# A change to a kernel

A Trainium2 kernel in raw Bass. Each change is traced through the code before it is run; then its result is given, and at the end why.

## The inputs

From the reference program:

~~~python
kernel_name = 'mk_adaln_d1_jaxref_r4_3e8f2e'
~~~

The reference program's inputs, by name, type and shape:

~~~text
L0_attn_x: float32 [4, 512, 512]
L0_attn_Wxproj: float32 [257, 512]
L0_attn_Winproj: float32 [128, 512]
L0_attn_Woutproj: float32 [512, 128]
L0_attn_conv_w: float32 [512, 1, 4]
L0_attn_conv_b: float32 [512]
L0_attn_A_log: float32 [128]
L0_attn_D: float32 [512]
L0_ffn_w_router: float32 [2, 512]
L0_ffn_w_fc: float32 [2, 2048, 512]
L0_ffn_w_proj: float32 [2, 512, 2048]
L0_c: float32 [4, 512]
L0_wmod: float32 [512, 3072]
~~~

## The kernel

This version passes the check below. Parts that the changes do not touch are left out, as marked.

~~~python
import concourse.bass as bass
from concourse import mybir
import numpy as np
from contextlib import ExitStack
F32 = mybir.dt.float32
F32R = mybir.dt.float32r
I32 = mybir.dt.int32
U32 = mybir.dt.uint32
ALU = mybir.AluOpType
ACT = mybir.ActivationFunctionType
P = 128
NB = 4
L = 512
DM = 512
S = 128
TAPS = 4
PAD = TAPS - 1
HID = 2048
NE = 2
TOK = NB * L
KT = DM // P
TJ = L // P
TILE = 256
SUB = TILE // P
NT = TOK // TILE + 1
ROWS = NT * TILE
HB = 256
NHB = HID // HB
HM = HB // P
CH = 8
ROW = DM + 8
XRING = 3
FIRST = 2
RING = 4
MODW = 3 * DM + 8
EPS = 1e-5
NO_TOKEN = 2 * TOK - 1
class Steps:
    def __init__(self, eng, sem):
        self.eng, self.sem, self.n = eng, sem, 0
    def mark(self, ins):
        ins.then_inc(self.sem, 1)
        self.n += 1
        return self.n
    def settle(self):
        self.eng.wait_ge(self.sem, self.n)
    def link(self, ins):
        self.mark(ins)
        self.settle()
def wait(eng, sem, count):
    if isinstance(count, int) and count <= 0:
        return
    eng.wait_ge(sem, count)
def build(nc, x, cT, wmod, wx, win, wout, conv_w, conv_b, A_log, Dvec, w_router, wffn, out):
    with ExitStack() as ctx:
        base = (nc.sbuf_base + 63) // 64 * 64
        def at(name, shape, dt, offset):
            return nc.alloc_sbuf_tensor_at(name, shape, dt, offset=base + offset)
        def sem(name):
            return ctx.enter_context(nc.semaphore(name))
        def psum(name):
            return ctx.enter_context(nc.psum_tensor(name, [P, 512], F32))
        CHB = CH * 512 * 4
# ... lines 64 to 66 left out
        XSB = KT * ROWS * 4
        o_acc = o_xs + 2 * XSB
        AB = HM * TILE * 4
# ... lines 70 to 89 left out
        def take(name, shape, dt=F32):
            o = cur[0]
            cur[0] += (int(np.prod(shape[1:])) * 4 + 31) // 32 * 32
            assert cur[0] <= o_const, cur[0] - o_const
            return at(name, shape, dt, o)
        x_in = take("x_in", [P, XRING, TJ, DM])
        u = take("u", [P, L])
# ... lines 97 to 101 left out
        Bu = take("Bu", [P, L])
        hs = take("hs", [P, L])
        hT = take("hT", [P, KT, L + PAD])
        o_xc = cur[0]
        xc = take("xc", [P, 2, KT, L])
        diag = take("diag", [P, NB, KT, P])
        woutg = take("woutg", [P, NB, DM])
        o_bc = cur[0]
        assert o_bc + (NB - 1) * MODW * 4 >= o_acc + FIRST * SUB * DM * 4
        bc = take("bc", [P, NB, MODW])
        wx_sb = take("wx_sb", [P, KT, 2 * S + 1])
# ... lines 113 to 124 left out
        def const(name, shape, dt=F32):
            o = cur[0]
            cur[0] += (int(np.prod(shape[1:])) * 4 + 31) // 32 * 32
            assert cur[0] <= top, cur[0] - top
            return at(name, shape, dt, o)
        ident = const("ident", [P, P])
        before = const("before", [P, P])
# ... lines 132 to 182 left out
        bank = [psum(f"bank{i}") for i in range(8)]
        pT = bank[0:2]
        pB, pC, pD, pX = bank[2:6]
        pR = bank[6:8]
        hP = bank[0:2]
        yP = bank[2:4]
        xP = bank[4:6]
        ga_dram = nc.dram_tensor("ga_rows", [NB, DM], F32, kind="Internal").ap()
        gb_dram = nc.dram_tensor("gb_rows", [NB, DM], F32, kind="Internal").ap()
        mod_dram = nc.dram_tensor("mod_rows", [NB, MODW], F32, kind="Internal").ap()
        rows_dram = nc.dram_tensor("sorted_tokens", [ROWS, DM], F32, kind="Internal").ap()
        res_dram = nc.dram_tensor("sorted_residuals", [ROWS, ROW], F32, kind="Internal").ap()
# ... lines 195 to 217 left out
        s_mm = sem("mod_row_done")
        s_mr = sem("mod_row_ready")
        s_g5 = sem("gb_row_copied")
        s_wdb = sem("delta_weights_ready")
        s_Dga = sem("D_ga_ready")
        s_diag = sem("diagonals_ready")
        s_wd = sem("router_difference_ready")
        s_wg = sem("out_weights_ready")
# ... lines 226 to 234 left out
        s_zT = sem("zT_done")
        s_hT = sem("hT_ready")
        s_y0 = sem("last_tap_ready")
        s_cv = sem("conv_done")
# ... lines 239 to 244 left out
        s_lw = sem("log_ready")
        s_dl = sem("delta_ready")
        s_dA = sem("decay_ready")
        s_bu = sem("Bu_ready")
        s_hm = sem("state_ready")
        s_y = sem("mixer_output_done")
        s_x2 = sem("x2_ready")
        s_ve2 = sem("expert_stats_ready")
        s_l2 = sem("expert_ln_step")
# ... lines 254 to 265 left out
        s_pf = sem("prefix_counts_done")
        s_rk = sem("ranks_ready")
        s_pos = sem("positions_ready")
        s_tid = sem("token_numbers_ready")
        s_n0 = sem("count_ready")
        s_first = sem("early_count_ready")
        s_dve = sem("dve_steps")
        s_xt = sem("sorted_transposed")
        s_xhi = sem("sorted_hi_ready")
        s_xlo = sem("sorted_lo_ready")
        s_whi = sem("weights_hi_ready")
        s_wlo = sem("weights_lo_ready")
        s_h = [sem(f"h_done{m}") for m in range(HM)]
        s_relu = [sem(f"relu_ready{m}") for m in range(HM)]
        s_q = [sem(f"twice_h_ready{m}") for m in range(HM)]
        s_ah = [sem(f"a_hi_ready{m}") for m in range(HM)]
        s_af = [sem(f"a_full_ready{m}") for m in range(HM)]
        s_al2 = [sem(f"a_lo_ready{m}") for m in range(HM)]
        s_yy = [sem(f"y_done{s}") for s in range(SUB)]
        s_au = [sem("a_used0"), s_yy[SUB - 1]]
        s_yu = [sem(f"y_used{s}") for s in range(SUB)]
        s_fin = sem("final_steps")
        s_or = [sem(f"out_row_ready{s}") for s in range(SUB)]
        EARLY = {1: (0, 1, 2), 2: (3, 4, 5), 3: (6, 7)}
        DVE_H2 = (2, 3)
        def h2_by_pool(b):
            return [j for j in range(TJ) if not (b == NB - 1 and j in DVE_H2)]
        def z2_by_act(b):
            return [j for j in range(TJ) if not (b == NB - 1 and j in DVE_H2)]
        def next_rows(t):
            return (t, t + 1) if t == FIRST else (t + 1,) if FIRST < t < NT - 1 else ()
        def split_after(t):
            return range(FIRST) if t == FIRST else (t - 1,) if t > FIRST else ()
        def out_bank(b, j):
            return pT[j % 2] if b == NB - 1 and j >= 2 else pR[j % 2]
        block = ctx.enter_context(nc.Block())
        @block.sync
        def _(sp):
            def load_wmod(n, row):
                sp.dma_start(wm[n][:, :, :], wmod[row]).then_inc(s_wm[n], 16)
            def load_x(b):
                wait(sp, s_x2, TJ * (b - XRING + 1))
                sp.dma_start(x_in[:, b % XRING], x[b]).then_inc(s_x[b], 16)
            def load_rows(tiles):
                for t in tiles:
                    sp.dma_start(sorted_rows[:, SUB * t:SUB * t + SUB],
                                 rows_dram[TILE * t:TILE * t + TILE].rearrange("(s p) d -> p s d", p=P)).then_inc(s_xs[t], 16)
            sp.dma_start(c_sb[:, :], cT).then_inc(s_c, 16)
            load_wmod(0, 1)
            load_x(0)
            load_wmod(1, 0)
            for dst, src in ((cw[:, :, :], conv_w), (cb[:, :], conv_b), (Dv[:, :], Dvec), (Al[:, :], A_log)):
                sp.dma_start(dst, src).then_inc(s_small, 16)
            load_wmod(2, 2)
            for dst, src in ((wx_sb[:, :, :], wx), (win_sb[:, :, :], win), (wout_sb[:, :], wout)):
                sp.dma_start(dst, src).then_inc(s_wt, 16)
            load_x(1)
            load_wmod(3, 4)
            sp.dma_start(wr[:, :, :].rearrange("p e d -> p (e d)"),
                         w_router.rearrange("e d -> (e d)").partition_broadcast(P)).then_inc(s_wr, 16)
            load_x(2)
            load_wmod(4, 3)
            load_wmod(5, 5)
            sp.wait_ge(s_mr, 3)
            sp.dma_start(ga_dram, modrow[:, 2, :]).then_inc(s_md, 16)
            sp.wait_ge(s_md, 16)
            for b in range(NB):
                sp.dma_start(ga_bc[:, b, :], ga_dram[b].partition_broadcast(P)).then_inc(s_gbc, 16)
            load_x(3)
            sp.wait_ge(s_mr, 5)
            sp.dma_start(mod_dram, packed[:, :]).then_inc(s_md, 16)
            sp.wait_ge(s_md, 32)
            for b in range(NB):
                sp.dma_start(bc[:, b, :], mod_dram[b].partition_broadcast(P)).then_inc(s_bc[b], 16)
            sp.wait_ge(s_mr, 6)
            sp.dma_start(gb_dram, modrow[:, 3, :]).then_inc(s_md, 16)
            sp.wait_ge(s_md, 48)
            for i in range(2):
                sp.dma_start(raw[:, 4 * i:4 * i + 4], wffn[0][:, 4 * i:4 * i + 4]).then_inc(s_raw[i], 16)
            sp.wait_ge(s_x2, TJ * NB)
            sp.wait_ge(s_first, 1)
            early_rows = sp.value_load(firstI[0:1, 0:1], min_val=0, max_val=(NB - 1) * L)
            with sp.If(early_rows > FIRST * TILE - 1):
                sp.wait_ge(s_sc1, 16 * (NB - 1) * TJ)
            with sp.Else():
                sp.wait_ge(s_sc1, 16 * (NB * TJ + SUB))
            load_rows(range(FIRST))
            for i in range(2):
                sp.wait_ge(s_whi, 4 * i + 4)
                sp.wait_ge(s_wlo, 4 * i + 4)
                sp.dma_start(raw[:, 4 * i:4 * i + 4], wffn[1, :, 4 * i:4 * i + 4]).then_inc(s_raw[i], 16)
            sp.wait_ge(s_sc1, 16 * (NB * TJ + SUB))
            load_rows(range(FIRST, NT))
            with sp.Fori(2, NHB) as hb:
                for i in range(2):
# ... lines 361 to 372 left out
        def _(pool):
# ... lines 374 to 388 left out
            for b in range(NB):
                pool.tensor_tensor(woutg[:, b, :], wout_sb[:, :], ga_bc[:, b, :], ALU.mult).then_inc(s_wg, 1)
            pool.memset(res[:, :, :, DM:ROW], 0.0).then_inc(s_pad, 1)
            pool.wait_ge(s_pad, 1)
            def low(hb, c):
                pool.wait_ge(s_whi, CH * hb + c + 1)
                pool.tensor_tensor(Wlo[:, hb % 2, c, :], raw[:, c, :], Whi[:, hb % 2, c, :].bitcast(F32),
                                   ALU.subtract).then_inc(s_wlo, 1)
            for b in range(NB):
# ... lines 398 to 409 left out
                for j in range(TJ):
                    if b == NB - 1 and j in DVE_H2:
                        pool.wait_ge(s_h2d, DVE_H2.index(j) + 1)
                    pool.indirect_dma_start(out=rows_dram, out_offset=bass.IndirectOffsetOnAxis(ap=posI[:, j:j + 1], axis=0),
# ... lines 414 to 431 left out
            def gather_gb(t):
                for s in range(SUB):
                    pool.wait_ge(s_rr[t % RING][s], 16 * (t // RING + 1))
                    wait(pool, s_or[s], t - RING + 1)
                    pool.indirect_dma_start(out=gb_row[t % RING][s][:, :], out_offset=None, in_=gb_dram,
                                            in_offset=bass.IndirectOffsetOnAxis(
                                                ap=res_row[t % RING][s][:, DM + 2:DM + 3].bitcast(I32), axis=0)).then_inc(s_gr[t % RING][s], 16)
# ... lines 439 to 441 left out
            for t in range(NT):
                for s in range(SUB):
                    pool.wait_ge(s_or[s], t + 1)
                    pool.indirect_dma_start(out=out, out_offset=bass.IndirectOffsetOnAxis(
                                                ap=res_row[t % RING][s][:, DM + 1:DM + 2].bitcast(I32), axis=0),
                                            in_=acc[:, SUB * t + s, :], in_offset=None, bounds_check=TOK - 1,
                                            oob_is_err=False).then_inc(s_out[t % RING][s], 16)
                if t + RING - 1 < NT:
                    gather_gb(t + RING - 1)
# ... lines 451 to 454 left out
        def _(act):
            def stats1(b):
                act.wait_ge(s_x[b], 16)
                wait(act, s_rs, b)
                act.wait_ge(s_zT, KT * b)
                for j in range(TJ):
                    act.activation(z[:, j, :], x_in[:, b % XRING, j, :], ACT.Identity, scale=-1.0 / DM,
                                   accum_out=nmean[:, j:j + 1]).then_inc(s_nmean, 1)
                for j in range(TJ):
                    act.wait_ge(s_nmean, TJ * (b - 2) + j + 1)
                    act.activation(z[:, j, :], x_in[:, b % XRING, j, :], ACT.Square, bias=nmean[:, j:j + 1],
                                   accum_out=sumsq[:, j:j + 1]).then_inc(s_sumsq, 1)
            def guess1(b):
                if b < 2:
                    act.wait_ge(s_zz, b + 1)
                    act.activation(lnv[:, :], ve[:, :], ACT.Ln).then_inc(s_l0, 1)
                else:
                    act.wait_ge(s_sumsq, TJ * (b - 1))
                    act.activation(lnv[:, :], sumsq[:, :], ACT.Ln, bias=eps_col[:, 0:1], scale=1.0 / DM).then_inc(s_l0, 1)
                act.wait_ge(s_l0, b + 1)
                act.activation(r0[:, :], lnv[:, :], ACT.Exp, scale=-0.5).then_inc(s_r0, 1)
            def normalize1(b):
                act.wait_ge(s_rs, b + 1)
                wait(act, s_zT, KT * b)
                for j in range(TJ):
                    act.activation(z[:, j, :], x_in[:, b % XRING, j, :], ACT.Identity, bias=nm[:, j:j + 1],
                                   scale=rs[:, j:j + 1]).then_inc(s_z, 1)
            def modulate1(b):
                wait(act, s_cv, KT * b)
                wait(act, s_pb, 2 * b)
                for k in range(KT):
                    act.wait_ge(s_zT, KT * b + k + 1)
                    act.activation(hT[:, k, PAD:PAD + L], pT[k % 2][:, :], ACT.Identity,
                                   bias=cols[:, 0, k, b:b + 1], scale=cols[:, 1, k, b:b + 1]).then_inc(s_hT, 1)
                if b >= 2:
                    margin_exp(b - 2)
                wait(act, s_y, TJ * (b - 1))
                for k in range(KT):
                    act.wait_ge(s_hT, KT * b + k + 1)
                    act.activation(xc[:, b % 2, k, :], hT[:, k, PAD:PAD + L], ACT.Identity,
                                   bias=cb[:, k:k + 1], scale=cw[:, k, PAD:TAPS]).then_inc(s_y0, 1)
            def exp_minus_abs(b):
                act.wait_ge(s_pd, b + 1)
                wait(act, s_dl, b)
                act.activation(u[:, :], pD[:, :], ACT.Abs).then_inc(s_ab, 1)
                act.wait_ge(s_ab, b + 1)
                act.activation(u[:, :], u[:, :], ACT.Exp, scale=-1.0).then_inc(s_u, 1)
            def log_part(b):
                act.wait_ge(s_w1, b + 1)
                act.activation(lw[:, :], w1[:, :], ACT.Ln).then_inc(s_lw, 1)
            def decay(b):
                act.wait_ge(s_dl, b + 1)
                wait(act, s_hm, b)
                act.activation(dA[:, :], delta[:, :], ACT.Exp, scale=Acol[:, 0:1]).then_inc(s_dA, 1)
            def guess2(b):
                act.wait_ge(s_ve2, b + 1)
                act.activation(lnv2[:, :], ve2[:, :], ACT.Ln).then_inc(s_l2, 1)
                act.wait_ge(s_l2, b + 1)
                act.activation(r02[:, :], lnv2[:, :], ACT.Exp, scale=-0.5).then_inc(s_r2, 1)
            def normalize2(b):
                act.wait_ge(s_rs2, b + 1)
                wait(act, s_sc1, 16 * TJ * b)
                for j in z2_by_act(b):
                    act.activation(h2[:, j, :], res[:, b % 2, j, 0:DM], ACT.Identity, bias=nm2[:, j:j + 1],
                                   scale=rs2[:, j:j + 1]).then_inc(s_z2, 1)
            def margin_exp(b):
                act.wait_ge(s_al, b + 1)
                act.activation(eal[:, :], al[:, :], ACT.Exp, scale=-1.0).then_inc(s_ea, 1)
            def diagonals(b):
                for k in range(KT):
                    act.activation(diag[:, b, k, :], ident[:, :], ACT.Identity, scale=Dga[:, k, b:b + 1]).then_inc(s_diag, 1)
            def split(hb, c):
                act.activation(Whi[:, hb % 2, c, :], raw[:, c, :], ACT.Copy).then_inc(s_whi, 1)
# ... lines 528 to 547 left out
            for b in range(NB):
                if b + 2 < NB:
                    stats1(b + 2)
                    guess1(b + 2)
                if b + 1 < NB:
                    diagonals(b + 1)
                for c in EARLY.get(b, ()):
                    act.wait_ge(s_raw[c // 4], 16)
                    split(0, c)
                if b + 1 < NB:
                    exp_minus_abs(b + 1)
                    log_part(b + 1)
                if b + 2 < NB:
                    normalize1(b + 2)
                if b + 1 < NB:
                    decay(b + 1)
                guess2(b)
                if b == 0:
                    act.wait_ge(s_wg, NB)
                normalize2(b)
                if b + 2 < NB:
                    modulate1(b + 2)
                else:
                    margin_exp(b)
            def high_rows(t):
                for s in range(SUB * t, SUB * t + SUB):
                    act.wait_ge(s_xt, s + 1)
                    act.activation(XShi[:, :, P * s:P * s + P], xP[s % 2][:, :].rearrange("p (k t) -> p k t", k=KT),
                                   ACT.Copy).then_inc(s_xhi, 1)
            def job(hb, t):
                i = NT * hb + t
                for m in range(HM):
                    act.wait_ge(s_h[m], i + 1)
                    wait(act, s_q[m], i)
                    act.activation(relu_h[:, m, :], hP[m][:, 0:TILE], ACT.Relu).then_inc(s_relu[m], 1)
                for m in range(HM):
                    act.wait_ge(s_q[m], i + 1)
                    wait(act, s_au[m], i)
                    act.activation(ahi[:, m, :], twice_h[:, m, :], ACT.Square, scale=0.5).then_inc(s_ah[m], 1)
                    wait(act, s_al2[m], i)
                    act.activation(a_full[:, m, :], twice_h[:, m, :], ACT.Square, scale=0.5).then_inc(s_af[m], 1)
            for t in range(FIRST):
                high_rows(t)
            for t in range(NT):
                for n in next_rows(t):
                    high_rows(n)
                job(0, t)
                if t == FIRST:
                    act.wait_ge(s_sc2, 16 * (NB * TJ + SUB))
                for c in split_after(t):
                    act.wait_ge(s_raw[c // 4], 32)
                    split(1, c)
            with act.Fori(1, NHB - 1) as hb:
                job(hb, 0)
                act.wait_ge(s_yy[SUB - 1], NT * hb)
                for i in range(2):
                    with act.Fori(4 * i, 4 * i + 4) as c:
                        job(hb, c + 1)
                        act.wait_ge(s_raw[i], 16 * (hb + 2))
                        split(hb + 1, c)
            with act.Fori(0, NT) as t:
                job(NHB - 1, t)
        @block.tensor
        def _(pe):
            def mod_row(r):
                wait(pe, s_mr, r - 1)
                if r >= 4:
                    pe.wait_ge(s_x2, r - 1)
                pe.wait_ge(s_wm[r], 16)
                for k in range(KT):
                    mm = pe.matmul(pR[r % 2][0:NB, :], sc[:, NB * k:NB * k + NB], wm[r][:, k, :],
                                   start=(k == 0), stop=(k == KT - 1))
                mm.then_inc(s_mm, 1)
            def mod_columns(rows):
                for n in rows:
                    for k in range(KT):
                        o = NB * (KT * n + k)
                        mm = pe.transpose(pX[:, o:o + NB], modrow[0:NB, n, P * k:P * k + P], ident[0:NB, 0:NB])
                mm.then_inc(s_mc, 1)
            def transposes1(b, ks=range(KT)):
                for k in ks:
                    wait(pe, s_hT, KT * b + k - 1)
                    for j in range(TJ):
                        if k == 0:
                            pe.wait_ge(s_z, TJ * b + j + 1)
                        mm = pe.transpose(pT[k % 2][:, P * j:P * j + P], z[:, j, P * k:P * k + P], ident[:, :])
                    mm.then_inc(s_zT, 1)
            def delta_product(b):
                wait(pe, s_dl, b)
                for k in range(KT):
                    pe.wait_ge(s_hT, KT * b + k + 1)
                    mm = pe.matmul(pD[:, :], wdb[:, k, :], hT[:, k, PAD:PAD + L], start=(k == 0), stop=(k == KT - 1))
                mm.then_inc(s_pd, 1)
            def B_C_products(b):
                wait(pe, s_hm, b)
                for n, bk in enumerate((pB, pC)):
                    for k in range(KT):
                        mm = pe.matmul(bk[:, :], wx_sb[:, k, S * n:S * n + S], hT[:, k, PAD:PAD + L],
                                       start=(k == 0), stop=(k == KT - 1))
                    mm.then_inc(s_pb, 1)
            def state_product(b):
                for k in range(KT):
                    pe.wait_ge(s_cv, KT * b + k + 1)
                    mm = pe.matmul(pX[:, :], win_sb[:, k, :], xc[:, b % 2, k, :], start=(k == 0), stop=(k == KT - 1))
                mm.then_inc(s_px, 1)
            def mixer_output(b):
                if b == 0:
                    pe.wait_ge(s_mr, 4)
                pe.wait_ge(s_hm, b + 1)
                pe.wait_ge(s_wg, b + 1)
                pe.wait_ge(s_diag, KT * (b + 1))
                for j in range(TJ):
                    if j < 2:
                        wait(pe, s_rk, b)
                    elif b < NB - 1:
                        pe.wait_ge(s_x2, TJ * b + j - 1)
                    else:
                        pe.wait_ge(s_hT, KT * NB)
                    bank_j = out_bank(b, j)
                    tokens = slice(P * j, P * j + P)
                    pe.matmul(bank_j[:, :], hs[:, tokens], woutg[:, b, :], start=True, stop=False)
                    for m in range(KT):
                        mm = pe.matmul(bank_j[:, P * m:P * m + P], xc[:, b % 2, m, tokens], diag[:, b, m, :],
                                       start=False, stop=(m == KT - 1))
                    mm.then_inc(s_y, 1)
            def prefix(b):
                if b == 0:
                    pe.wait_ge(s_g5, 1)
                pe.wait_ge(s_m1, b + 1)
                pe.wait_ge(s_x2, TJ * (b + 1))
                pe.matmul(pR[0][:, 0:TJ], before[:, :], m1[:, :], start=True, stop=True).then_inc(s_pf, 1)
                pe.matmul(pR[1][:, 0:TJ], ones[:, :], m1[:, :], start=True, stop=True).then_inc(s_pf, 1)
            pe.wait_ge(s_silu, 1)
            mod_row(0)
            mod_row(1)
            pe.wait_ge(s_const, 8)
            pe.wait_ge(s_mr, 2)
            mod_columns((0, 1))
            mod_row(2)
            transposes1(0)
            pe.wait_ge(s_wdb, 1)
            delta_product(0)
            B_C_products(0)
            pe.wait_ge(s_mr, 3)
            pe.wait_ge(s_cols, 1)
            mod_columns((2,))
            mod_row(3)
            pe.wait_ge(s_cols, 2)
            state_product(0)
            transposes1(1)
            for b in range(NB):
                mixer_output(b)
                if b + 1 < NB:
                    delta_product(b + 1)
                if b == 0:
                    mod_row(4)
                    mod_row(5)
                if b + 1 < NB:
                    B_C_products(b + 1)
                    state_product(b + 1)
                if b + 2 < NB:
                    transposes1(b + 2, (0, 1))
                prefix(b)
                if b + 2 < NB:
                    transposes1(b + 2, (2, 3))
            def transpose_rows(t):
                for s in range(SUB * t, SUB * t + SUB):
                    pe.wait_ge(s_xs[t], 16)
                    wait(pe, s_xhi, s - 1)
                    wait(pe, s_xlo, s - 1)
                    for k in range(KT):
                        mm = pe.transpose(xP[s % 2][:, P * k:P * k + P], sorted_rows[:, s, P * k:P * k + P], ident[:, :])
                    mm.then_inc(s_xt, 1)
            PARTS = ((0, 0), (0, 1), (1, 0))
            W, XS, A = (Whi, Wlo), (XShi, XSlo), (ahi, alo)
            def fc(par, hb, t):
                i = NT * hb + t
                def body(e):
                    for m in range(HM):
                        n = 0
                        for k in range(KT):
                            for wp, xp in PARTS:
                                o = HB * (k % 2) + P * m
                                mm = pe.matmul(hP[m][:, 0:TILE], W[wp][:, par, 2 * e + k // 2, o:o + P],
                                               XS[xp][:, k, bass.ds(t * TILE, TILE)],
                                               start=(n == 0), stop=(n == 3 * KT - 1))
                                n += 1
                        mm.then_inc(s_h[m], 1)
                for m in range(HM):
                    wait(pe, s_q[m], i)
                with pe.If(n0 > t * TILE):
                    body(0)
                with pe.Else():
                    body(1)
            def proj(par, hb, t):
                i = NT * hb + t
                def body(e, subs):
                    for m in range(HM):
                        for s in range(SUB):
                            if s not in subs:
                                if m == HM - 1:
                                    pe.matmul(yP[s][:, :], ahi[:, m, P * s:P * s + P], Whi[:, par, 4 + 2 * e + m, :],
                                              start=True, stop=True).then_inc(s_yy[s], 1)
                                continue
                            for n, (ap, wp) in enumerate(PARTS):
                                mm = pe.matmul(yP[s][:, :], A[ap][:, m, P * s:P * s + P], W[wp][:, par, 4 + 2 * e + m, :],
                                               start=(m == 0 and n == 0), stop=(m == HM - 1 and n == 2))
                            if m == HM - 1:
                                mm.then_inc(s_yy[s], 1)
                        if m < HM - 1:
                            mm.then_inc(s_au[m], 1)
                for m in range(HM):
                    pe.wait_ge(s_al2[m], i + 1)
                for s in range(SUB):
                    wait(pe, s_yu[s], i)
                with pe.If(n0 > t * TILE):
                    with pe.If(n0 > t * TILE + P):
                        body(0, (0, 1))
                    with pe.Else():
                        body(0, (0,))
                with pe.Else():
                    with pe.If(n0 > t * TILE - P):
                        body(1, (1,))
                    with pe.Else():
                        body(1, (0, 1))
            def fc_weights_ready(hb):
                pe.wait_ge(s_whi, CH * hb + CH // 2)
                pe.wait_ge(s_wlo, CH * hb + CH // 2)
            def proj_weights_ready(hb):
                pe.wait_ge(s_whi, CH * (hb + 1))
                pe.wait_ge(s_wlo, CH * (hb + 1))
            def rest_of_block(par, hb, last=False):
                fc(par, hb, 1)
                proj_weights_ready(hb)
                proj(par, hb, 0)
                with pe.Fori(2, NT) as t:
                    fc(par, hb, t)
                    proj(par, hb, t - 1)
                if not last:
                    fc_weights_ready(hb + 1)
                    fc(1 - par, hb + 1, 0)
                proj(par, hb, NT - 1)
            pe.wait_ge(s_rk, NB)
            for t in range(FIRST):
                transpose_rows(t)
            pe.wait_ge(s_n0, 2)
            n0 = pe.value_load(n0I[0:1, 0:1], min_val=0, max_val=TOK)
            fc_weights_ready(0)
            proj_weights_ready(0)
            for t in range(NT):
                if t == FIRST:
                    proj(0, 0, t - 1)
                for n in next_rows(t):
                    transpose_rows(n)
                pe.wait_ge(s_xhi, SUB * (t + 1))
                pe.wait_ge(s_xlo, SUB * (t + 1))
                fc(0, 0, t)
                if t > 0 and t != FIRST:
                    proj(0, 0, t - 1)
            fc_weights_ready(1)
            fc(1, 1, 0)
            proj(0, 0, NT - 1)
            with pe.Fori(0, NHB // 2 - 1) as pair:
                rest_of_block(1, 2 * pair + 1)
                rest_of_block(0, 2 * pair + 2)
            rest_of_block(1, NHB - 1, last=True)
        @block.vector
        def _(dve):
            own = Steps(dve, s_dve)
            z2_done = {}
            def stats(rows, stt, mvt, vet, done):
                if rows is not None:
                    for j in range(TJ):
                        own.mark(dve.bn_stats(stt[:, j, :], rows(j)))
                own.settle()
                dve.sem_inc(s_pass, 1)
                for j in range(TJ):
                    own.mark(dve.bn_aggr(mvt[:, j, :], stt[:, j, :]))
                own.settle()
                dve.tensor_scalar(vet[:, :], mvt[:, :, 1], EPS, None, ALU.add).then_inc(done, 1)
            def newton1_steps(b):
                def first():
                    dve.wait_ge(s_r0, b + 1)
                    wait(dve, s_z, TJ * b)
                    own.mark(dve.tensor_tensor(tt[:, :], r0[:, :], r0[:, :], ALU.mult))
                    dve.wait_ge(s_sumsq, TJ * (b - 1))
                    own.link(dve.tensor_scalar(ve[:, :], sumsq[:, :], 1.0 / DM, EPS, ALU.mult, ALU.add))
                def second():
                    own.mark(dve.tensor_tensor(tt[:, :], tt[:, :], ve[:, :], ALU.mult))
                def third():
                    own.settle()
                    own.mark(dve.tensor_scalar(tt[:, :], tt[:, :], -0.5, 1.5, ALU.mult, ALU.add))
                def fourth():
                    own.settle()
                    own.link(dve.tensor_tensor(rs[:, :], r0[:, :], tt[:, :], ALU.mult))
                    dve.tensor_tensor(nm[:, :], nmean[:, :], rs[:, :], ALU.mult).then_inc(s_rs, 1)
                return first, second, third, fourth
            def newton(vet, guess, tmp, rst, mvt, nmt, ready):
                own.link(dve.tensor_tensor(tmp[:, :], guess[:, :], guess[:, :], ALU.mult))
                own.link(dve.tensor_tensor(tmp[:, :], tmp[:, :], vet[:, :], ALU.mult))
                own.link(dve.tensor_scalar(tmp[:, :], tmp[:, :], -0.5, 1.5, ALU.mult, ALU.add))
                own.link(dve.tensor_tensor(rst[:, :], guess[:, :], tmp[:, :], ALU.mult))
                dve.scalar_tensor_tensor(nmt[:, :], mvt[:, :, 0], -1.0, rst[:, :], ALU.mult, ALU.mult).then_inc(ready, 1)
            def stats1(b):
                dve.wait_ge(s_x[b], 16)
                wait(dve, s_rs, b)
                stats(lambda j: x_in[:, b % XRING, j, :], st, mv, ve, s_zz)
            def newton1(b):
                dve.wait_ge(s_r0, b + 1)
                dve.wait_ge(s_zz, b + 1)
                wait(dve, s_z, TJ * b)
                newton(ve, r0, tt, rs, mv, nm, s_rs)
            def conv(b, tap, ks, done):
                for k in ks:
                    if tap == 0:
                        dve.wait_ge(s_y0, KT * b + k + 1)
                    else:
                        dve.wait_ge(s_dve, done[k])
                    ins = dve.scalar_tensor_tensor(xc[:, b % 2, k, :], hT[:, k, tap:tap + L],
                                                   cw[:, k, tap:tap + 1], xc[:, b % 2, k, :], ALU.mult, ALU.add)
                    if tap < PAD - 1:
                        done[k] = own.mark(ins)
                    else:
                        ins.then_inc(s_cv, 1)
            def softplus_residue(b):
                dve.wait_ge(s_u, b + 1)
                wait(dve, s_lw, b)
                dve.tensor_scalar(w1[:, :], u[:, :], 1.0, None, ALU.add).then_inc(s_w1, 1)
                dve.wait_ge(s_w1, b + 1)
                own.link(dve.scalar_tensor_tensor(u[:, :], w1[:, :], -1.0, u[:, :], ALU.add, ALU.subtract))
            def softplus(b):
                dve.wait_ge(s_lw, b + 1)
                own.link(dve.tensor_tensor(lw[:, :], lw[:, :], u[:, :], ALU.subtract))
                wait(dve, s_dA, b)
                dve.scalar_tensor_tensor(delta[:, :], pD[:, :], 0.0, lw[:, :], ALU.max, ALU.add).then_inc(s_dl, 1)
            def scan(b):
                p = b - 1
                dve.wait_ge(s_dl, b + 1)
                dve.wait_ge(s_pb, 2 * b + 1)
                own.mark(dve.tensor_tensor(Bu[:, :], delta[:, :], pB[:, :], ALU.mult))
# ... lines 888 to 895 left out
                dve.wait_ge(s_dA, b + 1)
                wait(dve, s_y, TJ * b)
                own.mark(dve.tensor_tensor_scan(hs[:, :], dA[:, :], Bu[:, :], 0.0, ALU.mult, ALU.add))
                if p >= 0:
                    ranks(p)
                own.settle()
                dve.wait_ge(s_pb, 2 * b + 2)
                dve.tensor_tensor(hs[:, :], hs[:, :], pC[:, :], ALU.mult).then_inc(s_hm, 1)
                if p >= 0:
                    positions(p)
                    top_weight(p)
            def residual(b, j):
                dve.wait_ge(s_y, TJ * b + j + 1)
                dve.tensor_tensor(res[:, b % 2, j, 0:DM], out_bank(b, j)[:, :], x_in[:, b % XRING, j, :], ALU.add).then_inc(s_x2, 1)
            def stats2(b):
                dve.wait_ge(s_x2, TJ * (b + 1))
                wait(dve, s_rs2, b)
                rows = lambda j: res[:, b % 2, j, 0:DM]
                if b == NB - 1:
                    own.mark(dve.bn_stats(st2[:, TJ - 1, :], rows(TJ - 1)))
                    rows = None
                stats(rows, st2, mv2, ve2, s_ve2)
            def newton2(b):
                dve.wait_ge(s_r2, b + 1)
                dve.wait_ge(s_ve2, b + 1)
                wait(dve, s_z2, TJ * b)
                newton(ve2, r02, tt2, rs2, mv2, nm2, s_rs2)
            def margins(b):
                dve.wait_ge(s_bc[b], 16)
                for j in range(TJ):
                    if j in z2_by_act(b):
                        dve.wait_ge(s_z2, TJ * b + j + 1)
                    else:
                        dve.wait_ge(s_dve, z2_done[j])
                    dve.tensor_tensor_reduce(junk[:, :], h2[:, j, :], bc[:, b, 2 * DM:3 * DM], 1.0, 0.0, ALU.mult, ALU.add,
# ... lines 931 to 935 left out
            def row_candidates(b):
                dve.wait_ge(s_m1, b + 1)
                own.link(dve.tensor_tensor(pos[:, :], m1[:, :], back[:, TJ * b:TJ * b + TJ], ALU.mult))
                own.mark(dve.tensor_tensor(pos[:, :], pos[:, :], tokF[:, TJ * b:TJ * b + TJ], ALU.add))
            def counts(b):
                dve.wait_ge(s_pf, 2 * b + 2)
                own.mark(dve.tensor_tensor_scan(incl[:, :], ones[:, 0:TJ], pR[1][:, 0:TJ], run[:, 0:1], ALU.mult, ALU.add))
            def ranks(b):
                own.settle()
                own.mark(dve.tensor_copy(run[:, :], incl[:, TJ - 1:TJ]))
                own.link(dve.tensor_tensor(rank[:, :], incl[:, :], pR[1][:, 0:TJ], ALU.subtract))
                dve.tensor_tensor(rank[:, :], rank[:, :], pR[0][:, 0:TJ], ALU.add).then_inc(s_rk, 1)
                if b == NB - 2:
                    own.link(dve.tensor_scalar(firstf[:, :], run[:, :], -1.0, float((NB - 1) * L), ALU.mult, ALU.add))
                    dve.tensor_copy(firstI[:, :], firstf[:, :]).then_inc(s_first, 1)
            def positions(b):
                dve.wait_ge(s_rk, b + 1)
                wait(dve, s_sc1, 16 * TJ * b)
                wait(dve, s_sc2, 16 * TJ * b)
                dve.tensor_tensor(posI[:, :], pos[:, :], rank[:, :], ALU.subtract).then_inc(s_pos, 1)
            def top_weight(b):
                dve.wait_ge(s_ea, b + 1)
                own.link(dve.tensor_scalar(den[:, :], eal[:, :], 1.0, None, ALU.add))
                dve.wait_ge(s_pad, 1)
                dve.reciprocal(res[:, b % 2, :, DM:DM + 1], den[:, :].rearrange("p (j o) -> p j o", o=1)).then_inc(s_tw, 1)
            def clamp(g, sg, ab, signal):
                own.link(dve.tensor_scalar(sg, g, 0.0, 2.0, ALU.is_ge, ALU.mult))
                own.link(dve.scalar_tensor_tensor(ab, g, -1.0, g, ALU.mult, ALU.max))
                own.link(dve.tensor_scalar(ab, ab, 0.25, None, ALU.max))
                dve.scalar_tensor_tensor(g, sg, -1.0, ab, ALU.add, ALU.mult).then_inc(signal, 1)
            def mod_row(r, dst, one):
                dve.wait_ge(s_mm, r + 1)
                return dve.tensor_scalar(dst, pR[r % 2][0:NB, :], one, None, ALU.add)
            def clamp_row(n):
                clamp(modrow[0:NB, n, :], junk[0:NB, :], modrow[0:NB, 0, :], s_mr)
            def columns(lo, hi, n):
                dve.wait_ge(s_mc, n)
                return dve.tensor_copy(cols[:, lo:hi, :, :].rearrange("p n k b -> p (n k b)"),
                                       pX[:, KT * NB * lo:KT * NB * hi])
            own.mark(dve.memset(ones[:, :], 1.0))
# ... lines 976 to 984 left out
            newton1(0)
            mod_row(0, modrow[0:NB, 1, :], 1.0).then_inc(s_mr, 1)
            mod_row(1, modrow[0:NB, 0, :], 0.0).then_inc(s_mr, 1)
            dve.wait_ge(s_wt, 48)
            for k in range(KT):
                ins = dve.tensor_scalar(wdb[:, k, :], ones[:, :], wx_sb[:, k, 2 * S:2 * S + 1], None, ALU.mult)
                if k < KT - 1:
                    own.mark(ins)
                else:
                    ins.then_inc(s_wdb, 1)
            columns(0, 2, 1).then_inc(s_cols, 1)
# ... lines 996 to 1014 left out
            for b in range(NB):
                nxt = b + 1 < NB
                scan(b)
                if b == 0:
                    own.link(mod_row(3, packed[0:NB, 0:DM], 1.0))
                    dve.tensor_tensor(packed[0:NB, 2 * DM:3 * DM], packed[0:NB, 0:DM], wdiff[0:NB, :], ALU.mult).then_inc(s_mr, 1)
                wait(dve, s_sc2, 16 * TJ * (b - 1))
                taps = {}
                newton_steps = newton1_steps(b + 2) if b + 2 < NB else None
                between = [lambda: conv(b + 1, 0, (0, 1), taps), lambda: conv(b + 1, 0, (2, 3), taps),
                           lambda: conv(b + 1, 1, (0, 1), taps), lambda: conv(b + 1, 1, (2, 3), taps)]
                for j in range(TJ):
                    if nxt:
                        between[j]()
                    residual(b, j)
                    if b + 2 < NB and j == 3:
                        newton_steps[0]()
                    if b == NB - 1 and j < TJ - 1:
                        dve.wait_ge(s_x2, TJ * b + j + 1)
                        own.mark(dve.bn_stats(st2[:, j, :], res[:, b % 2, j, 0:DM]))
                if nxt:
                    for k in range(KT):
                        if k == 2:
                            softplus_residue(b + 1)
                        conv(b + 1, 2, (k,), taps)
                        if newton_steps and k < 3:
                            newton_steps[k + 1]()
                    softplus(b + 1)
                if b == 0:
                    own.link(mod_row(4, packed[0:NB, DM:2 * DM], 0.0))
                    dve.tensor_tensor_reduce(junk[0:NB, :], packed[0:NB, DM:2 * DM], wdiff[0:NB, :], 1.0, 0.0, ALU.mult,
                                             ALU.add, packed[0:NB, 3 * DM:3 * DM + 1]).then_inc(s_mr, 1)
                    dve.wait_ge(s_mr, 5)
                stats2(b)
                newton2(b)
# ... lines 1050 to 1074 left out
                if b == 0:
                    dve.wait_ge(s_g5, 1)
                    clamp_row(3)
            def low_rows(t):
                for s in range(SUB * t, SUB * t + SUB):
                    dve.wait_ge(s_xhi, s + 1)
                    dve.tensor_tensor(XSlo[:, :, P * s:P * s + P], xP[s % 2][:, :].rearrange("p (k t) -> p k t", k=KT),
                                      XShi[:, :, P * s:P * s + P].bitcast(F32), ALU.subtract).then_inc(s_xlo, 1)
            def twice(hb, t):
                i = NT * hb + t
                for m in range(HM):
                    dve.wait_ge(s_relu[m], i + 1)
                    wait(dve, s_af[m], i)
                    dve.tensor_tensor(twice_h[:, m, :], relu_h[:, m, :], hP[m][:, 0:TILE], ALU.add).then_inc(s_q[m], 1)
            def low(hb, t):
                i = NT * hb + t
                for m in range(HM):
                    dve.wait_ge(s_af[m], i + 1)
                    wait(dve, s_au[m], i)
                    dve.tensor_tensor(alo[:, m, :], a_full[:, m, :], ahi[:, m, :].bitcast(F32),
                                      ALU.subtract).then_inc(s_al2[m], 1)
            def accumulate(mode, hb, t):
                i = NT * hb + t
                for s in range(SUB):
                    dve.wait_ge(s_yy[s], i + 1)
                    sub = acc[:, bass.ds(SUB * t + s, 1), :].rearrange("p o d -> p (o d)")
                    if mode == "first":
                        dve.tensor_copy(sub, yP[s][:, :]).then_inc(s_yu[s], 1)
                    else:
                        dve.tensor_tensor(sub, sub, yP[s][:, :], ALU.add).then_inc(s_yu[s], 1)
            def finish_rows(t):
                for s in range(SUB):
                    sub, row = acc[:, SUB * t + s, :], res_row[t % RING][s]
                    dve.wait_ge(s_yu[s], NT * (NHB - 1) + t + 1)
                    dve.wait_ge(s_rr[t % RING][s], 16 * (t // RING + 1))
                    dve.wait_ge(s_gr[t % RING][s], 16 * (t // RING + 1))
                    dve.scalar_tensor_tensor(sub, sub, row[:, DM:DM + 1], gb_row[t % RING][s][:, :], ALU.mult,
                                             ALU.mult).then_inc(s_fin, 1)
                for s in range(SUB):
                    sub, row = acc[:, SUB * t + s, :], res_row[t % RING][s]
                    dve.wait_ge(s_fin, SUB * t + s + 1)
                    dve.tensor_tensor(sub, sub, row[:, 0:DM], ALU.add).then_inc(s_or[s], 1)
            def finish_block(mode, hb):
                twice(hb, 0)
                accumulate(mode, hb - 1, NT - 1)
                low(hb, 0)
            for t in range(FIRST):
                low_rows(t)
            for t in range(NT):
                if t == FIRST:
                    accumulate("first", 0, t - 1)
                for n in next_rows(t):
                    low_rows(n)
                twice(0, t)
                if t > 0 and t != FIRST:
                    accumulate("first", 0, t - 1)
                low(0, t)
            finish_block("first", 1)
            with dve.Fori(1, NHB - 1) as hb:
                with dve.Fori(1, NT) as t:
                    twice(hb, t)
                    accumulate("add", hb, t - 1)
                    low(hb, t)
                finish_block("add", hb + 1)
            for t in range(1, NT):
                twice(NHB - 1, t)
                accumulate("add", NHB - 1, t - 1)
                low(NHB - 1, t)
                finish_rows(t - 1)
            accumulate("add", NHB - 1, NT - 1)
            finish_rows(NT - 1)
def kernel(**inputs):
    import concourse.bacc as bacc
    from concourse.bass_utils import run_bass_kernel_spmd as run_spmd
    a = {k.removeprefix("L0_"): np.asarray(v) for k, v in inputs.items()}
    def rows(m):
        return m.reshape(m.shape[0] // P, P, -1).transpose(1, 0, 2)
    fc = a["ffn_w_fc"].reshape(NE, NHB, HB, KT, P).transpose(1, 4, 0, 3, 2).reshape(NHB, P, CH // 2, 512)
    proj = a["ffn_w_proj"].reshape(NE, DM, NHB, HM, P).transpose(2, 4, 0, 3, 1).reshape(NHB, P, CH // 2, 512)
    arrays = {
        "x": a["attn_x"].reshape(NB, TJ, P, DM).transpose(0, 2, 1, 3),
        "cT": rows(a["c"].T).reshape(P, KT * NB),
# ... lines 1157 to 1167 left out
    arrays = {k: np.ascontiguousarray(v) for k, v in arrays.items()}
    nc = bacc.Bacc("TRN2", target_bir_lowering=False, num_devices=1)
    args = [nc.dram_tensor(k, v.shape, mybir.dt.from_np(v.dtype), kind="ExternalInput").ap() for k, v in arrays.items()]
    out = nc.dram_tensor("out", (TOK, DM), F32, kind="ExternalOutput").ap()
    build(nc, *args, out)
    r = run_spmd(nc, [arrays], core_ids=[0])
    return r.results[0]["out"].reshape(NB, L, DM)
~~~

## The check

Each version is built for the chip and then run in the instruction-level simulator with its race detector on. The run must end, and the outputs must be finite and agree with the reference within bounds. A version can fail by a data race, a semaphore race, a deadlock, NaN or inf, wrong values, a read of memory that it has not written, or a refusal by the build. The simulator fills memory that was never written with NaN and refuses most reads of bytes that still belong to an earlier tile.

## Change 1, to the kernel above

~~~diff
--- before.py
+++ after.py
@@ -293,11 +293,11 @@
         def z2_by_act(b):
             return [j for j in range(TJ) if not (b == NB - 1 and j in DVE_H2)]
         def next_rows(t):
-            return (t, t + 1) if t == FIRST else (t + 1,) if FIRST < t < NT - 1 else ()
+            return (t + 1,) if t == FIRST else (t + 1,) if FIRST < t < NT - 1 else ()
         def split_after(t):
             return range(FIRST) if t == FIRST else (t - 1,) if t > FIRST else ()
         def out_bank(b, j):
-            return pT[j % 2] if b == NB - 1 and j >= 2 else pR[j % 2]
+            return (pD, pT[0], pT[1], pR[0])[j] if b == NB - 1 else (pD, pR[0], pR[1], pR[0])[j]
         block = ctx.enter_context(nc.Block())
         @block.sync
         def _(sp):
@@ -574,12 +574,14 @@
                     act.wait_ge(s_xt, s + 1)
                     act.activation(XShi[:, :, P * s:P * s + P], xP[s % 2][:, :].rearrange("p (k t) -> p k t", k=KT),
                                    ACT.Copy).then_inc(s_xhi, 1)
-            def job(hb, t):
+            def job(hb, t, between=()):
                 i = NT * hb + t
                 for m in range(HM):
                     act.wait_ge(s_h[m], i + 1)
                     wait(act, s_q[m], i)
                     act.activation(relu_h[:, m, :], hP[m][:, 0:TILE], ACT.Relu).then_inc(s_relu[m], 1)
+                for n in between:
+                    high_rows(n)
                 for m in range(HM):
                     act.wait_ge(s_q[m], i + 1)
                     wait(act, s_au[m], i)
@@ -591,7 +593,7 @@
             for t in range(NT):
                 for n in next_rows(t):
                     high_rows(n)
-                job(0, t)
+                job(0, t, (FIRST,) if t == FIRST - 1 else ())
                 if t == FIRST:
                     act.wait_ge(s_sc2, 16 * (NB * TJ + SUB))
                 for c in split_after(t):
@@ -650,26 +652,37 @@
                     pe.wait_ge(s_cv, KT * b + k + 1)
                     mm = pe.matmul(pX[:, :], win_sb[:, k, :], xc[:, b % 2, k, :], start=(k == 0), stop=(k == KT - 1))
                 mm.then_inc(s_px, 1)
+            def skip_product(b, j):
+                out_j = out_bank(b, j)
+                if out_j is pD:
+                    pe.wait_ge(s_dl, b + 1)
+                elif out_j in pT:
+                    pe.wait_ge(s_hT, KT * NB)
+                elif b < NB - 1 and j == TJ - 1:
+                    pe.wait_ge(s_x2, TJ * b + 2)
+                else:
+                    wait(pe, s_rk, b)
+                    if b == 0:
+                        pe.wait_ge(s_mr, 4)
+                pe.wait_ge(s_diag, KT * (b + 1))
+                for m in range(KT):
+                    pe.matmul(out_j[:, P * m:P * m + P], xc[:, b % 2, m, P * j:P * j + P], diag[:, b, m, :],
+                              start=(m == 0), stop=False)
+            def state_output(b, j):
+                pe.matmul(out_bank(b, j)[:, :], hs[:, P * j:P * j + P], woutg[:, b, :], start=False, stop=True).then_inc(s_y, 1)
+            def early_skips(b):
+                return (0, 1, 2) if b == NB - 1 else (0,)
             def mixer_output(b):
-                if b == 0:
-                    pe.wait_ge(s_mr, 4)
+                late = [j for j in range(TJ) if j not in early_skips(b)]
+                own_bank = late if b == NB - 1 else late[:-1]
+                for j in own_bank:
+                    skip_product(b, j)
                 pe.wait_ge(s_hm, b + 1)
                 pe.wait_ge(s_wg, b + 1)
-                pe.wait_ge(s_diag, KT * (b + 1))
                 for j in range(TJ):
-                    if j < 2:
-                        wait(pe, s_rk, b)
-                    elif b < NB - 1:
-                        pe.wait_ge(s_x2, TJ * b + j - 1)
-                    else:
-                        pe.wait_ge(s_hT, KT * NB)
-                    bank_j = out_bank(b, j)
-                    tokens = slice(P * j, P * j + P)
-                    pe.matmul(bank_j[:, :], hs[:, tokens], woutg[:, b, :], start=True, stop=False)
-                    for m in range(KT):
-                        mm = pe.matmul(bank_j[:, P * m:P * m + P], xc[:, b % 2, m, tokens], diag[:, b, m, :],
-                                       start=False, stop=(m == KT - 1))
-                    mm.then_inc(s_y, 1)
+                    if j in late and j not in own_bank:
+                        skip_product(b, j)
+                    state_output(b, j)
             def prefix(b):
                 if b == 0:
                     pe.wait_ge(s_g5, 1)
@@ -695,11 +708,14 @@
             pe.wait_ge(s_cols, 2)
             state_product(0)
             transposes1(1)
+            skip_product(0, 0)
             for b in range(NB):
                 mixer_output(b)
                 if b + 1 < NB:
+                    pe.wait_ge(s_x2, TJ * b + 1)
                     delta_product(b + 1)
                 if b == 0:
+                    pe.wait_ge(s_x2, TJ)
                     mod_row(4)
                     mod_row(5)
                 if b + 1 < NB:
@@ -707,6 +723,9 @@
                     state_product(b + 1)
                 if b + 2 < NB:
                     transposes1(b + 2, (0, 1))
+                if b + 1 < NB:
+                    for j in early_skips(b + 1):
+                        skip_product(b + 1, j)
                 prefix(b)
                 if b + 2 < NB:
                     transposes1(b + 2, (2, 3))
@@ -795,13 +814,15 @@
             fc_weights_ready(0)
             proj_weights_ready(0)
             for t in range(NT):
+                for n in next_rows(t):
+                    transpose_rows(n)
                 if t == FIRST:
                     proj(0, 0, t - 1)
-                for n in next_rows(t):
-                    transpose_rows(n)
                 pe.wait_ge(s_xhi, SUB * (t + 1))
                 pe.wait_ge(s_xlo, SUB * (t + 1))
                 fc(0, 0, t)
+                if t == FIRST - 1:
+                    transpose_rows(FIRST)
                 if t > 0 and t != FIRST:
                     proj(0, 0, t - 1)
             fc_weights_ready(1)
@@ -1121,11 +1142,13 @@
             for t in range(FIRST):
                 low_rows(t)
             for t in range(NT):
+                for n in next_rows(t):
+                    low_rows(n)
                 if t == FIRST:
                     accumulate("first", 0, t - 1)
-                for n in next_rows(t):
-                    low_rows(n)
                 twice(0, t)
+                if t == FIRST - 1:
+                    low_rows(FIRST)
                 if t > 0 and t != FIRST:
                     accumulate("first", 0, t - 1)
                 low(0, t)
~~~

### Trace

1. The diff, hunk by hunk.
- `next_rows(FIRST)` becomes `(t + 1,)`. `out_bank` becomes pD, pR0, pR1, pR0 for b<3 and pD, pT0, pT1, pR0 for b=3.
- ACT `job` gains `between`. Row tile 2 is handled inside job(0, 1), touching xP, XShi and s_xhi.
- PE `mixer_output` is split into `skip_product` (xc×diag, `start=(m == 0)`) and `state_output` (hs×woutg, start=False, increments s_y).
- `skip_product(0, 0)` is added before the loop. Waits on s_x2 are added before `delta_product(b + 1)` and `mod_row(4)`.
- Early skips of b+1 are placed before `prefix(b)`.
- PE transposes rows before proj(1) at t=2, and row tile 2 after fc(0,0,1).
- DVE `low_rows` is moved in the same way.

2. Row tile coverage. NT = 2048/256+1 = 9. The prologue handles tiles 0 and 1, t=1 handles tile 2, t=2 gives (3,), t=3 gives (4,), t=7 gives (8,), and t=8 gives (). Each tile appears once, in ascending order, on PE, ACT and DVE, so s_xt, s_xhi and s_xlo still count by s.

3. Accumulation bits. `skip_product` with m=0 uses start=True on columns 0:128. The Trainium skill's PSUM page says this clears the written bits of the whole 2 KiB bank in the written quadrants. The output covers all 128 partitions, so m=1..3 with start=False find clear bits and overwrite columns 128:512. `state_output` with start=False then finds all 512 columns set and adds. The sum is hs·woutg plus xc·diag, as before. Only the order of the fp32 additions differs.

4. Can another matmul touch an open bank between the skip and the state output?
- pD after skip(b+1,0): `prefix(b)` uses pR0/pR1, `transposes1(b + 2, (2, 3))` uses pT, and the next `delta_product` comes after mixer_output(b+1). None uses pD.
- pT0/pT1 after skip(3,1) and skip(3,2), issued at b=2: transposes1 needs b+2<4, so none follows. prefix(2) uses pR only.
- pR0/pR1 in mixer_output(b) for b<3: only state outputs follow. j=3 reopens pR0 after j=1 is closed and read.

5. pD handover. Before skip(b,0), the readers of delta(b) are ACT `Abs` and DVE `softplus`. softplus waits s_lw b+1, which follows s_w1, s_u and s_ab, so Abs is complete too. `pe.wait_ge(s_dl, b + 1)` covers both. After state_output(b,0), residual(b,0) reads pD and raises s_x2 to 4b+1. `pe.wait_ge(s_x2, TJ * b + 1)` precedes delta_product(b+1), which writes pD. At b=3 the next writer is transpose_rows through xP[0]. It sits behind prefix(3), which waits s_x2 16, so that reuse is ordered.

6. pR handover. At b=0, skip(0,1) takes pR0 and skip(0,2) takes pR1, and both wait s_mr 4. The DVE reads of mod_row(2) and mod_row(3) are therefore over. For b=1 and b=2, `wait(pe, s_rk, b)` is met by the last instruction of ranks(b-1), which comes after the settled scan and the linked subtract that read pR1. skip(b,3) on pR0 waits s_x2 4b+2, which is residual(b,1), the reader of pR0. skip(3,3) waits s_rk 3. mod_row(4) waits s_x2 4, so residuals (0,1), (0,2) and (0,3) have all read. prefix waits s_x2 4(b+1).

7. pT handover. Skips (3,1) and (3,2) wait s_hT 16, the last ACT read of pT in modulate1(3). fc later writes hP, the same banks, and prefix(3)'s wait for s_x2 16 has closed residuals (3,1) and (3,2). The test `out_j in pT` compares handles of distinct names. It finds pT members by identity and should be false for pR.

8. Operands of the early skips. Is xc ready? state_product(b+1) waits s_cv 4(b+1)+k+1 for every k and is earlier on PE. state_product(0) precedes skip(0,0). diag is covered by s_diag 4(b+1) inside `skip_product`. Is xc overwritten too soon? ACT's write for block b waits s_y 4(b-1). The last of those increments comes from the last state output of b-2, issued after that block's skips, and the TensorE page says matmuls complete in program order.

9. Can the new waits form a cycle? In iteration b, PE stops at skip(b+1,0) until softplus(b+1).
- DVE reaches it after residuals b (s_y 4b+4, already issued), conv(b+1) (s_y0 from modulate1(b+1)), and newton steps for b+2 (s_r0 and s_sumsq from ACT).
- ACT's stats1(b+2) waits s_zT 4(b+2), complete from the previous PE iteration. For b=0 that is transposes1(1).
- ACT's exp_minus_abs(b+1) needs s_pd b+2, issued. counts(b), which needs prefix(b), is after stats2 and so after softplus.
- transposes1(b+2,(0,1)), ahead of the skip, needs normalize1(b+2). That follows the fourth newton step, also independent of prefix(b).
At b=2 the extra wait is s_hT 16. modulate1(3) runs in ACT iteration 1, with s_cv 12, s_pb 6 and s_al 2. All are from iteration 1, and its transposes end PE iteration 1. No cycle closes.

10. mixer_output(b) now waits s_rk b before s_hm. ranks(b-1) lies inside scan(b), after hs is scanned and before s_hm. scan(b) needs s_y 4b and s_pb 2b+1, supplied by earlier PE work, and s_dA b+1, raised by ACT's decay(b) behind s_dl b+1. At b=0, s_mr 4 is raised after scan(0), before any residual. skip(0,0) does not need it. The first and middle blocks proceed. Parts of the vector and scalar prologue are left out, but skip(0,0) adds only s_dl 1 and s_diag 4. The old mixer needed s_diag 4 outright and s_dl 1 through s_hm, with no PE work between.

11. Residual at j=3. PE order is state(b,0), state(b,1), state(b,2), wait s_x2 4b+2, skip(b,3), state(b,3). DVE needs s_y 4b+1 and 4b+2 for the first two residuals, so the wait resolves. At b=3 no such wait exists.

12. FFN at t=1.
- PE: fc(1), then transpose_rows(2): s=4 wants xhi/xlo 3, s=5 wants 4. Both are met by `wait_ge(s_xhi, SUB * (t + 1))` = 4 and its XSlo twin. s_xs[2] needs all first scatters and whi/wlo 8, which are earlier work.
- ACT: relu for m=0,1, then high_rows(2) on s_xt 5, 6, then squares.
- DVE: twice(0,1), low_rows(2), accumulate(0,0), low(0,1). twice comes before low_rows, so ACT's later s_q wait is met.
- proj(0,0,0) needs s_al2 1 from low(0,0).

13. FFN at t=2. PE transposes s=6 (xhi/xlo 5) and s=7 (6), both produced at t=1. It then runs proj(0,0,1) on s_al2 2 from low(0,1), which DVE issues before low_rows(3). low(0,1) needs s_au 1, given by proj(0,0,0) before these transposes. ACT's high_rows(3) precedes job(0,2), and DVE's low_rows(3) precedes accumulate(0,1). The orders match. At t=3 to t=7 the DVE and PE sequences are unchanged.

14. Overlaid SBUF. XS tile 2 is now written before acc tiles 0 and 1 instead of after. Its source still loads only after the full s_sc1, and ACT's s_sc2 wait stood after high_rows(2) in the old code too. The XS declarations are among the left-out lines, but no ordering that protected this write is removed. acc tiles 0 and 1 become later, never earlier.

15. Weighing. No unordered bank reuse, lost accumulation bit or cycle was found. The riskiest new access is the pair of early skips into pT0 and pT1 at b=2, closed by `pe.wait_ge(s_hT, KT * NB)`. Next is pD, closed by s_dl and s_x2. Remaining doubt lies in the hidden layout and in handle comparison. The forecast is that the version passes.

Verdict before the run: it passes the check (chance of passing: 88 in 100).

### Result

The version passed the check.

## Why change 1 passed

A near version failed with a data race:

~~~text
PsumBankConflict: PSUM bank conflict (core 0): DVE READ(bank6) and the earlier PE WRITE(bank6) both use PSUM bank 6, partitions 0-31, and nothing orders them: the earlier instruction is PE instruction #104 and engine DVE is only synchronized with PE instructions through #96.
Prior Instruction I-1512 :  PE Matmult out=[dt.float32@bank6_set:[[512, 4], [1, 512]]] in=[dt.float32@wm4_102_set+1536:[[2048, 128], [1, 512]], dt.float32@sc_114_set+12:[[16, 128], [1, 4]]] start_tensor_calc=False stop_tensor_calc=True tile_size=(128, 32) tile_position=(0, 0)  update:S[mod_row_done]++1
[cut]
~~~

From that version to this one:

~~~diff
--- before.py
+++ after.py
@@ -716,4 +716,5 @@
                     delta_product(b + 1)
                 if b == 0:
+                    pe.wait_ge(s_x2, TJ)
                     mod_row(4)
                     mod_row(5)
~~~

The tightest spot is bank 6, `pR[0]`. The passing kernel put output j=3 of block 0 in `pR[1]`. `mod_row(4)` writes `pR[0]`, so its own `pe.wait_ge(s_x2, r - 1)`, that is 3, covered the last reader, `residual(0, 2)`.

The new `out_bank` puts j=1 and j=3 in `pR[0]`. A count of 3 then leaves `residual(0, 3)` free to read while `mod_row(4)` writes. The added `pe.wait_ge(s_x2, TJ)` raises the wait to 4, so all four residuals have read.

The near version lacks exactly that line. Its message names the PE write to bank6 from `wm4` that increments `mod_row_done`, which is `mod_row(4)`, and a DVE read of bank6. The read is likely `residual(0, 3)`, since the message does not identify it further. DVE was synchronized with PE only through #96, while the write is #104.

The deciding rule is in the message: two engines using one PSUM bank and partitions need an order. The Trainium skill's PSUM page says the same per bank and quadrant.

The skip-first sums hold too: `start=(m == 0)` clears the bank's bits once and every later product adds or overwrites correctly.

The trace in hindsight. The forecast was right. Step 6 decided it: `mod_row(4)` waits s_x2 4, after the j=3 reader of pR0. It did not note that the function's own wait reaches only 3, which is what the near version shows. Step 9 placed `counts(b)` after `stats2`, though its call is in left-out lines. Step 14 rested on the left-out XS layout, and step 7 guessed how `out_j in pT` compares handles. The pass settles these doubts for this simulator run; a run on the chip is not run.

To carry over. When a change remaps which PSUM bank an output uses, recompute for every other writer of that bank whether its wait count still covers the bank's last reader, including counts written as a formula such as `r - 1`.
